# A change to a kernel

A Trainium2 kernel in raw Bass. Each change is traced through the code before it is run; then its result is given, and at the end why.

## The inputs

From the reference program:

~~~python
kernel_name = 'mk_macaron_d2_jaxref_r8_85de09'
~~~

The reference program's inputs, by name, type and shape:

~~~text
L0_attn_in_features: float32 [4, 512, 128]
L0_attn_q_proj_weight: float32 [128, 128]
L0_attn_k_proj_weight: float32 [128, 128]
L0_attn_v_proj_weight: float32 [128, 128]
L0_attn_o_proj_weight: float32 [128, 128]
L0_ffn_gate_w: float32 [16, 128]
L0_ffn_gate_bias: float32 [16]
L0_ffn_Wg: float32 [16, 64, 128]
L0_ffn_Wu: float32 [16, 64, 128]
L0_ffn_Wd: float32 [16, 128, 64]
L0_ffn_Ws_g: float32 [128, 128]
L0_ffn_Ws_u: float32 [128, 128]
L0_ffn_Ws_d: float32 [128, 128]
L1_attn_Wa: float32 [128, 128]
L1_attn_Wx: float32 [128, 128]
L1_attn_ba: float32 [128]
L1_attn_bx: float32 [128]
L1_attn_Lam: float32 [128]
L1_ffn_wg: float32 [128, 8]
L1_ffn_w1: float32 [8, 128, 512]
L1_ffn_b1: float32 [8, 512]
L1_ffn_w2: float32 [8, 512, 128]
L1_ffn_b2: float32 [8, 128]
~~~

## The kernel

This version passes the check below. Parts that the changes do not touch are left out, as marked.

~~~python
from contextlib import ExitStack
import concourse.bass as bass
from concourse import mybir
F32 = mybir.dt.float32
F32R = mybir.dt.float32r
BF16 = mybir.dt.bfloat16
U32 = mybir.dt.uint32
ALU = mybir.AluOpType
ACT = mybir.ActivationFunctionType
X = mybir.AxisListType.X
XY = mybir.AxisListType.XY
P = 128
B, S = 4, 512
TB = S // P
NT = B * TB
E0, I0, G0, TOPG, TOPK = 16, 64, 4, 2, 4
NH, DH = 16, 8
HG = NH // 4
E1, H1 = 8, 512
CAP = B * S // E1
HC = H1 // P
R_TOK, R_GATE, R_MEAN, R_RSTD, ROW = P, P + 1, P + 2, P + 3, P + 4
EPS = 1e-5
BIG = 1e30
C_ID, C_TRI, C_MASK, C_MG, C_NI8, C_E256, C_CQ, C_CK, C_KB, C_TOK = 0, 128, 256, 384, 416, 424, 432, 433, 434, 435
C_N = C_TOK + NT
# ... lines 27 to 32 stand in the diff
Q_UNITS = ([(0, 0, 4, P)] + [(1, h, 2, 2 * P) for h in (0, 2)] + [(2, h, 1, 3 * P) for h in range(4)] +
           [(3, h, 1, 4 * P) for h in range(4)])
K_UNITS = ([(0, h, 1, 4 * P) for h in range(4)] + [(1, h, 1, 3 * P) for h in range(4)] +
           [(2, h, 2, 2 * P) for h in (0, 2)] + [(3, 0, 4, P)])
UN = len(K_UNITS)
K_LAST = [max(n for n, u in enumerate(K_UNITS) if u[0] == k) for k in range(TB)]
def build(nc, x_in, wup, wdn, proj, w1, w2, vecs, bias0, b2, consts, out):
    ctx = ExitStack()
    with ctx:
        def sb(name, shape, dt=F32):
            return ctx.enter_context(nc.sbuf_tensor(name, shape, dt))
        def sem(name):
            return ctx.enter_context(nc.semaphore(name))
        xs = sb("xs", [P, NT, ROW])
        xn = sb("xn", [P, NT, P])
        stats = sb("stats", [P, 2, TB, 6])
        veps = sb("veps", [P, 2, TB])
        mhalf = sb("mhalf", [P, TB])
        xh = [sb(f"xh{i}", [P, S], F32R) for i in range(3)]
        xl = [sb(f"xl{i}", [P, S], F32R) for i in range(3)]
        cst = sb("cst", [P, C_N])
        identb = sb("identb", [P, P], BF16)
        maskb = sb("maskb", [P, P], BF16)
        trib = sb("trib", [P, P], BF16)
        onesb = sb("onesb", [P, P], BF16)
        mgb = sb("mgb", [P, 32], BF16)
        arena_f = sb("arena_f", [P, 8192])
        arena_r = sb("arena_r", [P, 8192], F32R)
        stage = arena_f[:, 0:4096]
        wuh = sb("wuh", [P, W_N], F32R)
        wul = sb("wul", [P, W_N], F32R)
        wds = sb("wds", [P, 9, P])
        pjh = sb("pjh", [P, PJ_N], F32R)
        pjl = sb("pjl", [P, PJ_N], F32R)
        w1h, w1l = arena_r[:, 0:4096], arena_r[:, 4096:8192]
        w2s = arena_f[:, 4096:8192].rearrange("p (c m) -> p c m", m=P)
        vec = sb("vec", [P, V_B1 + E1 * HC])
        b0s = sb("b0s", [P, E0])
# ... lines 71 to 91 left out
              for i in range(2)]
        mpad = [sb(f"mpad{i}", [P, TB, P]) for i in range(2)]
        pt = [arena_f[:, S * i:S * i + S] for i in range(8)]
        pair = sb("pair", [P, 2048])
        ots = [pair[:, S * i:S * i + S] for i in range(2)]
        orec = sb("orec", [P, TB, 4])
        oh_, ol_ = sb("oh_", [P, S], F32R), sb("ol_", [P, S], F32R)
        otok = [pair[:, 1024 + S * i:1024 + S * i + S].rearrange("p (t h c) -> p t h c", t=TB, h=NH) for i in range(2)]
        lg, ex, wt, we = (sb(n, [P, TB, E1]) for n in ("lg", "ex", "wt", "we"))
        t4 = sb("t4", [P, 7, TB])
        ohb = sb("ohb", [P, NT, E1], BF16)
        idx_s, idx_t = sb("idx_s", [P, NT], U32), sb("idx_t", [P, NT], U32)
        xd = sb("xd", [P, NT, ROW])
        xe = [sil[:, i, 0:CAP].rearrange("p (t d) -> p t d", d=P) for i in range(2)]
        dh, dl = ([x[i][:, 0:CAP] for i in range(2)] for x in (xh, xl))
        hT = [pair[:, 1024 * i:1024 * i + 1024].rearrange("p (c t) -> p c t", c=HC) for i in range(2)]
        eos = [act[:, i, 0:CAP].rearrange("p (t d) -> p t d", d=P) for i in range(2)]
        empty = sb("empty", [P, ROW])
        rr, ii = arena_f[:, 0:2048], arena_f[:, 2048:4096]
        xf = sb("xf", [P, B * S])
        aa = xn[:, :, :].rearrange("p t d -> p (t d)")
        c8, one = sb("c8", [P, 1]), sb("one", [P, 1])
        ps = ctx.enter_context(nc.psum_tensor("ps", [P, 8, 512], F32))
        GU = [ps[:, 2 * i:2 * i + 2, :] for i in range(2)]
        TRB = [ps[:, 4 + i, :] for i in range(2)]
        YB = ps[:, 6, :]
        MB = ps[:, 7, :]
        SL = [ps[:, i, :] for i in range(6)]
        disp = [nc.dram_tensor(f"disp{m}", (E1 * CAP, ROW), F32, kind="Internal").ap() for m in range(2)]
        x_mid = nc.dram_tensor("x_mid", (B * S, P), F32, kind="Internal").ap()
        tok_out = [x_mid, out]
        ident = cst[:, C_ID:C_ID + P]
# ... lines 124 to 129 stand in the diff
        presets = sem("presets")
        pool_own = sem("pool_own")
        w_hi, w_lo = sem("w_hi"), sem("w_lo")
        dve = sem("dve")
        ln_stat, ln_rstd, ln_xn = sem("ln_stat"), sem("ln_rstd"), sem("ln_xn")
        xt_hi, xt_lo = sem("xt_hi"), sem("xt_lo")
        misc, misc_free = sem("misc"), sem("misc_free")
        up_done, silu_done, mul_done, cw_done = sem("up_done"), sem("silu_done"), sem("mul_done"), sem("cw_done")
        tr_done, at_done, dn_done, y_read = sem("tr_done"), sem("at_done"), sem("dn_done"), sem("y_read")
        routed, sig_done = sem("routed"), sem("sig_done")
        p1_done, p2_done, pv_done = sem("p1_done"), sem("p2_done"), sem("pv_done")
        max_done, exp_done, tri_done, pv_read = sem("max_done"), sem("exp_done"), sem("tri_done"), sem("pv_read")
        kz_in = [sem(f"kz_in{i}") for i in range(3)]
        x_att = sem("x_att")
        o_hi, o_lo = sem("o_hi"), sem("o_lo")
        lg_sub, lg_exp = sem("lg_sub"), sem("lg_exp")
        oh_done, idx_done, scat = sem("oh_done"), sem("idx_done"), sem("scat")
        in_xd = [sem(f"in_xd{e}") for e in range(E1)]
        d_hi, up1, ha, hb, dn1, eo_done = (sem(n) for n in ("d_hi", "up1", "ha", "hb", "dn1", "eo_done"))
        eo_out = [sem(f"eo_out{i}") for i in range(2)]
        gat = [sem(f"gat{b}") for b in range(B)]
        eo_idx, xe_done, kept = sem("eo_idx"), sem("xe_done"), sem("kept")
        rg_mm, rg_sig, rg_a, rg_a2, rg_sq, rg_y = (sem(n) for n in ("rg_mm", "rg_sig", "rg_a", "rg_a2", "rg_sq", "rg_y"))
        lam_abs, lam_exp, lam_done = sem("lam_abs"), sem("lam_exp"), sem("lam_done")
        NG, NU, NF = B * HG, UN * B * HG, 3 * NT
        P_LAG, V_LAG = 14, 18
        STEPS = range(NU + V_LAG)
        side = {}
        def put(key, i, *op):
            side.setdefault((key, i), []).append(op)
        def front(key, i, st, b, steps):
            for n, name in steps:
# ... lines 162 to 164 left out
        front("pre", 0, ST_F0, 0, L0_FRONT)
        for b in range(1, B):
            front("f0", 3 * TB * (b - 1), ST_F0, b, L0_FRONT)
        for i in range(-30, NU + V_LAG + 20):
            for name, every, shift, count in (("S", UN * HG, -30, B), ("A", UN * HG, -26, B), ("T", UN * HG, -23, B),
# ... lines 170 to 173 left out
                if rest == 0 and 0 <= n < count:
                    if i < 0:
                        put("f0", NF + 2 + i // 2, name, ST_AT, n)
# ... lines 177 to 180 left out
        front("at", NU - 60, ST_F1, 0, [(3 * n, name) for n, (_, name) in enumerate(L0_FRONT)])
        for b in range(1, B):
            front("f1", 3 * TB * (b - 1), ST_F1, b, L0_FRONT)
# ... lines 184 to 194 left out
        for i, (name, b) in enumerate(RG_ORDER):
# ... lines 196 to 201 left out
        KEYS = [("pre", 11), ("f0", NF + 3), ("at", len(STEPS)), ("f1", NF + 3), ("m0", 8), ("rg", len(RG_ORDER)), ("m1", 0)]
# ... lines 203 to 206 left out
        for key, count in KEYS:
            for i in range(count):
# ... lines 209 to 218 left out
                if key in ("f0", "f1"):
                    if i < NF:
                        plan_pe.append(("up", int(key[1]), i))
# ... lines 222 to 226 left out
                    if 0 <= i - P_LAG < NU:
                        slots.append(("P2", i - P_LAG))
                        plan_pe.append(("P2", 0, i - P_LAG))
                    g, n = divmod(i - V_LAG, UN)
                    if i >= V_LAG and n in K_LAST:
                        plan_pe.append(("PV", 0, TB * g + K_LAST.index(n)))
            if key in ("m0", "m1"):
                for e in range(-1, E1 + 1):
                    if e + 1 < E1:
                        use("XT", int(key[1]), e + 1)
                    if 0 <= e < E1:
                        plan_pe.append(("U1", int(key[1]), e))
                    if e >= 1:
                        plan_pe.append(("D1", int(key[1]), e - 1))
        at = {op: i for i, op in enumerate(nmisc)}
        first_rg = at["T", ST_RG, 0]
        ln = {op: i for i, op in enumerate(norms)}
        part = {op: 2 if op[0] == ST_M0 else op[1] % 2 for op in norms}
        C_CASTS = 4 + 3
        PRESETS = 1 + 1 + 2 + 2 + 1
        hi_at = {op: i for i, op in enumerate(op for op in nmisc if op[0] in "TQK")}
        block = ctx.enter_context(nc.Block())
        def tile(st, b, j):
            return xn[:, TB * b + j, :]
        def sum_unit(j):
            return TB * (j // UN) + K_UNITS[j % UN][0]
        def router_tiles(st, b):
            return slice(TB * b, TB * b + TB)
        def router_step(st, b):
            return b if st == ST_M0 else B + b
        @block.sync
        def _(sp):
# ... lines 259 to 266 stand in the diff
            sp.dma_start(b2s[:, :, :], b2.partition_broadcast(P)).then_inc(in_v, 16)
            sp.wait_ge(presets, PRESETS)
# ... lines 269 to 275 stand in the diff
                if g >= 3:
                    sp.wait_ge(p2_done, UN * (g - 2))
                for h in range(4):
                    r = slice(32 * h, 32 * h + 32)
                    sp.dma_start(kz[g % 3][r, h, :].bitcast(F32), krow[g % 2][r, :].bitcast(F32)).then_inc(kz_in[g % 3], 16)
            for g in range(NG):
                key_rows(g)
            sp.wait_ge(pv_done, TB * NG)
            sp.dma_start(stage, w1).then_inc(in_w1, 16)
            sp.dma_start(w2s, w2).then_inc(in_w2, 16)
            def by_token(dram, b):
                return dram[S * b:S * b + S, :].rearrange("(t p) d -> p t d", p=P)
            for m in range(2):
                for b in range(B):
                    if m == 0:
                        sp.wait_ge(y_read, NT + TB * (b + 1))
                    else:
                        sp.wait_ge(misc_free, at["YT", ST_RG, b] + 1)
                    sp.dma_start(by_token(tok_out[m], b), xs[:, TB * b:TB * b + TB, 0:P]).then_inc(kept, 16)
                for e in range(E1):
                    sp.wait_ge(scat, 16 * NT * (m + 1))
                    n = CAP // P
                    sp.dma_start(xd[:, n * e:n * e + n, :],
                                 disp[m][CAP * e:CAP * e + CAP, :].rearrange("(t p) d -> p t d", p=P)).then_inc(in_xd[e], 16)
                for i in range(2):
                    sp.wait_ge(eo_out[i], 16 * NT // 2 * (m + 1))
                if m == 0:
                    for b in range(B):
                        sp.dma_start(xs[:, TB * b:TB * b + TB, 0:P], by_token(x_mid, b)).then_inc(gat[b], 16)
            sp.wait_ge(kept, 16 * 2 * B)
        @block.gpsimd
        def _(pool):
# ... lines 308 to 356 left out
            def besides(key, i):
                for name, st, b in beside(key, i):
                    if name == "S":
                        power(st, b)
                    if name == "D":
                        dispatch(st, b)
                    if name == "E":
                        square(b)
            for key, count in KEYS:
                for i in range(count):
                    besides(key, i)
                    if key in ("f0", "f1") and i < NF:
                        weigh(int(key[1]), i)
                    if key == "at" and 0 <= i - P_LAG < NU:
                        diagonal(i - P_LAG)
                if key == "pre":
                    pool.memset(arena_r[:, 0:6144].bitcast(F32), 0.0).then_inc(presets, 1)
                    pool.memset(arena_f[:, 4096:8192], 0.0).then_inc(pool_own, 1)
                    for i in range(2):
                        pool.memset(mpad[i][:, :, :], 0.0).then_inc(presets, 1)
                    pool.wait_ge(pool_own, 3)
                    for i in range(2):
                        pool.memset(va[i][:, :, :, DH], 1.0).then_inc(presets, 1)
                    pool.memset(onesb[:, :], 1.0).then_inc(presets, 1)
                if key in ("m0", "m1"):
                    collect(int(key[1]))
        @block.scalar
        def _(sc):
            def split_hi(dst, src, wait, value):
                sc.wait_ge(wait, value)
                sc.copy(dst, src).then_inc(w_hi, 1)
            sc.wait_ge(in_c, 16)
# ... lines 389 to 395 stand in the diff
                rows_t = bank(("T", st, b))
                ins = sc.copy(xh[part[st, b]][:, :], rows_t)
                if st == ST_RG:
                    ins = sc.copy(xf[:, S * b:S * b + S], rows_t)
                ins.then_inc(xt_hi, 1)
            def scores(st, b):
                s = 0 if st == ST_F0 else 1
                sc.wait_ge(misc, at["R", st, b] + 1)
                if b or s:
                    sc.wait_ge(routed, B * s + b)
                sc.activation(sig[:, :], MB[:, 0:TB * E0], ACT.Sigmoid).then_inc(misc_free, 1)
            def silu(s, i):
                n = 3 * NT * s + i
                w = 512 if i % 3 < 2 else P
                sc.wait_ge(up_done, n + 1)
                if n >= 2:
                    sc.wait_ge(mul_done, n - 1)
                sc.activation(sil[:, n % 2, 0:w], GU[n % 2][:, 0, 0:w], ACT.Silu).then_inc(silu_done, 1)
            def evac(s, i):
                n = 3 * NT * s + i
                w = 512 if i % 3 < 2 else P
                sc.wait_ge(tr_done, n + 1)
                if n >= 2:
                    sc.wait_ge(dn_done, n - 1)
                sc.copy(actT[:, n % 2, 0:w], TRB[n % 2][:, 0:w]).then_inc(at_done, 1)
            def exp_unit(j):
                _, _, nh, w = K_UNITS[j % UN]
                k = slots.index(("P2", j))
                src = SL[k % 6].rearrange("p (h q) -> p h q", h=nh)[:, :, 0:w]
                sc.wait_ge(p2_done, j + 1)
                if j >= 8:
                    sc.wait_ge(pv_done, sum_unit(j - 8) + 1)
                sc.activation(pt[j % 8][:, 0:nh * w].rearrange("p (h q) -> p h q", h=nh), src, ACT.Exp,
                              scale=DH ** -0.5).then_inc(exp_done, 1)
            def besides(key, i):
                for name, st, n in beside(key, i):
                    op = (name, st, n)
                    if name == "T":
                        hi(st, n)
                    if name == "R":
                        scores(st, n)
                    if name == "V":
                        sc.wait_ge(misc, at[op] + 1)
                        if n == 0:
                            sc.wait_ge(presets, PRESETS)
                        if n >= 2:
                            sc.wait_ge(pv_done, TB * HG * (n - 1))
                        sc.copy(va[n % 2][:, :, :, 0:DH],
                                MB.rearrange("p (t h c) -> p t h c", h=NH, c=DH)).then_inc(misc_free, 1)
                    if name == "Q":
                        sc.wait_ge(misc, at[op] + 1)
                        sc.copy(qkh[:, :], MB).then_inc(xt_hi, 1)
                    if name == "K":
                        sc.wait_ge(misc, at[op] + 1)
                        sc.activation(qkh[:, :], MB, ACT.Identity, bias=cst[:, C_KB:C_KB + 1]).then_inc(xt_hi, 1)
                    if name == "FT":
                        sc.wait_ge(misc, at[op] + 1)
                        sc.copy(oh_[:, :], MB).then_inc(o_hi, 1)
                    if name == "m1":
                        bl = router_tiles(st, n)
                        w = bl.stop - bl.start
                        sc.wait_ge(lg_sub, router_step(st, n) + 1)
                        sc.activation(ex[:, 0:w, :], lg[:, 0:w, :], ACT.Exp).then_inc(lg_exp, 1)
                    if name == "G":
                        sc.wait_ge(rg_mm, n + 1)
                        for k, dst in ((0, rr), (1, ii)):
                            ins = sc.activation(dst[:, S * n:S * n + S], GU[n % 2][:, k, :], ACT.Sigmoid,
                                                bias=vec[:, V_BA + k:V_BA + k + 1])
                        ins.then_inc(rg_sig, 1)
                    if name == "E":
                        sl = slice(S * n, S * n + S)
                        if n == 0:
                            sc.wait_ge(lam_done, 1)
                            sc.wait_ge(rg_sig, B)
                            sc.wait_ge(misc, at["T", ST_RG, B - 1] + 1)
                        sc.activation(aa[:, sl], rr[:, sl], ACT.Exp, scale=c8[:, 0:1]).then_inc(rg_a, 1)
                    if name == "H":
                        sl = slice(S * n, S * n + S)
                        sc.wait_ge(rg_a2, n + 1)
                        sc.activation(rr[:, sl], rr[:, sl], ACT.Sqrt, bias=one[:, 0:1], scale=-1.0).then_inc(rg_sq, 1)
            def sums(g):
                sc.wait_ge(pv_done, TB * g + TB)
                if g >= 2:
                    sc.wait_ge(misc, at["OT", ST_AT, g - 2] + 1)
                sc.copy(ots[g % 2], YB).then_inc(pv_read, 1)
            def moe(m):
                def relu(e):
                    n = E1 * m + e
                    sc.wait_ge(up1, n + 1)
                    if n >= 2:
                        sc.wait_ge(dn1, n - 1)
                    for c in range(2):
                        ins = sc.activation(hT[e % 2][:, c, :], GU[e % 2][:, 0, CAP * c:CAP * c + CAP], ACT.Relu,
                                            bias=vec[:, V_B1 + HC * e + c:V_B1 + HC * e + c + 1])
                    ins.then_inc(ha, 1)
                for e in range(-1, E1):
                    if e + 1 < E1:
                        sc.wait_ge(misc, at["XT", m, e + 1] + 1)
                        sc.copy(dh[(e + 1) % 2][:, :], MB[:, 0:CAP]).then_inc(d_hi, 1)
                    if e >= 0:
                        relu(e)
# ... lines 497 to 507 stand in the diff
                    if key in ("f0", "f1"):
                        if i < NF:
                            silu(int(key[1]), i)
                        if 2 <= i < NF + 2:
                            evac(int(key[1]), i - 2)
                    if key == "at":
                        if 0 <= i - P_LAG < NU:
                            exp_unit(i - P_LAG)
                        if i >= V_LAG and (i - V_LAG) % UN == UN - 1:
                            sums((i - V_LAG) // UN)
                if key in ("m0", "m1"):
                    moe(int(key[1]))
        @block.vector
        def _(v):
            steps = [0]
            def did(ins):
                steps[0] += 1
                ins.then_inc(dve, 1)
            def settle():
                v.wait_ge(dve, steps[0])
            def link(ins):
                did(ins)
                settle()
            v.memset(one[:, :], 1.0).then_inc(c_cast, 1)
            v.memset(msk[:, :, E0:], 2.0 * BIG).then_inc(c_cast, 1)
            v.wait_ge(in_c, 16)
            v.tensor_copy(xs[:, :, R_TOK], cst[:, C_TOK:C_TOK + NT]).then_inc(c_cast, 1)
            def split_lo(dst, src, high, count):
                v.wait_ge(w_hi, count)
                v.tensor_tensor(dst, src, high.bitcast(F32), ALU.subtract).then_inc(w_lo, 1)
            def norm_stats(st, b):
# ... lines 539 to 555 left out
            def half_in(st, b):
                L = ln[st, b]
                v.wait_ge(ln_xn, L + 1)
                sl = slice(TB * b, TB * b + TB)
                did(v.scalar_tensor_tensor(xs[:, sl, 0:P], xn[:, sl, :], 0.5, xs[:, sl, 0:P], ALU.mult, ALU.add))
# ... lines 561 to 585 left out
            def group_scores(st, b):
                v.wait_ge(misc_free, at["R", st, b] + 1)
                link(v.tensor_tensor(sf.rearrange("p (t e) -> p t e", e=E0), sig[:, :].rearrange("p (t e) -> p t e", e=E0),
                                     b0s[:, :].unsqueeze(1).broadcast_to([P, TB, E0]), ALU.add))
# ... lines 590 to 606 left out
            def weights(st, b):
                nb = (0 if st == ST_F0 else B) + b
# ... lines 609 to 618 left out
            def mul(s, i):
                n = 3 * NT * s + i
                w = 512 if i % 3 < 2 else P
                v.wait_ge(silu_done, n + 1)
                if n >= 3:
                    v.wait_ge(tr_done, n - 2)
                v.tensor_tensor(act[:, n % 3, 0:w], sil[:, n % 2, 0:w], GU[n % 2][:, 1, 0:w], ALU.mult).then_inc(mul_done, 1)
            def add_y(s, t):
                v.wait_ge(dn_done, 3 * NT * s + 3 * t + 3)
                v.scalar_tensor_tensor(xs[:, t, 0:P], YB[:, 0:P], 0.5, xs[:, t, 0:P], ALU.mult, ALU.add).then_inc(y_read, 1)
            def max_unit(i):
                g, n = divmod(i, UN)
                q, h0, nh, w = Q_UNITS[n]
                src = SL[slots.index(("P1", i)) % 6].rearrange("p (h k) -> p h k", h=nh)[:, :, 0:w]
                v.wait_ge(p1_done, i + 1)
                if n == 0 and g >= 2:
                    v.wait_ge(misc, at["M", ST_AT, g - 2] + 1)
                dst = mpad[g % 2][:, q, :].rearrange("p (h c) -> p h c", h=4)[:, h0:h0 + nh, 24]
                v.tensor_reduce(dst, src, X, ALU.max, negate=True).then_inc(max_done, 1)
            def rows(name, g, dst, column):
                v.wait_ge(xt_hi, hi_at[name, ST_AT, g] + 1)
                v.scalar_tensor_tensor(dst, qkh[:, :].bitcast(F32), cst[:, column:column + 1], MB,
                                       ALU.mult, ALU.add).then_inc(misc_free, 1)
            def besides(key, i):
                for name, st, n in beside(key, i):
                    op = (name, st, n)
                    if name == "S":
                        if st == ST_F0 and n == 1:
                            v.wait_ge(in_xr, 16)
                        settle_xs(st, n)
                        norm_stats(st, n)
                    if name == "A":
# ... lines 651 to 657 stand in the diff
                    if name == "r1":
                        group_mask()
                    if name == "r2":
                        settle()
                        for t in range(TB):
                            did(v.max(best[:, t, :], msk[:, t, :]))
                    if name == "r3":
                        settle()
                        for t in range(TB):
                            did(v.match_replace(left[:, t, :], best[:, t, :], msk[:, t, :], -2.0 * BIG))
                    if name == "r4":
                        weights(st, n)
                    if name == "m1":
                        first_choice(st, n)
                    if name == "m2":
                        gates(st, n)
                    if name == "m3":
                        positions(st, n)
                    if name == "M":
                        v.wait_ge(misc, at[op] + 1)
                        if n >= 2:
                            v.wait_ge(p2_done, UN * (n - 1))
                        v.tensor_tensor(qaug[n % 2][:, :], qraw[n % 2][:, :].bitcast(F32), MB,
                                        ALU.add).then_inc(misc_free, 1)
                    if name == "Q":
                        if n >= 2:
                            v.wait_ge(p1_done, UN * (n - 1))
                        rows("Q", n, qraw[n % 2][:, :], C_CQ)
                    if name == "K":
                        if n >= 2:
                            v.wait_ge(kz_in[(n - 2) % 3], 64 * ((n - 2) // 3 + 1))
                        rows("K", n, krow[n % 2][:, :], C_CK)
# ... lines 690 to 718 left out
            def settle_xs(st, b):
                if st == ST_AT:
                    v.wait_ge(y_read, TB * (b + 1))
                if st == ST_F1:
# ... lines 723 to 782 left out
                        x = xd[:, CAP // P * e + t, :]
                        ins = v.scalar_tensor_tensor(eos[e % 2][:, t, :], TRB[e % 2][:, P * t:P * t + P],
                                                     x[:, R_GATE:R_MEAN], x[:, 0:P], ALU.mult, ALU.add)
                    ins.then_inc(eo_done, 1)
                def rows_in(e):
                    n = slice(CAP // P * e, CAP // P * (e + 1))
                    v.wait_ge(in_xd[e], 16 * (m + 1))
                    if E1 * m + e >= 2:
                        v.wait_ge(misc, at["XT", m - (e < 2), (e - 2) % E1] + 1)
                    for t in range(CAP // P):
                        x = xd[:, CAP // P * e + t, :]
                        ins = v.tensor_scalar(xe[e % 2][:, t, :], x[:, 0:P], x[:, R_MEAN:R_RSTD], x[:, R_RSTD:ROW],
                                              ALU.subtract, ALU.mult)
                    ins.then_inc(xe_done, 1)
                    v.tensor_copy(idx_t[:, n], xd[:, n, R_TOK]).then_inc(eo_idx, 1)
                    for t in range(CAP // P):
                        x = xd[:, CAP // P * e + t, :]
                        did(v.scalar_tensor_tensor(x[:, 0:P], b2s[:, e, :], x[:, R_GATE:R_MEAN], x[:, 0:P],
                                                   ALU.mult, ALU.add))
                rows_in(0)
                for e in range(-1, E1 + 2):
                    if e + 1 < E1:
                        v.wait_ge(d_hi, E1 * m + e + 2)
                        v.tensor_tensor(dl[(e + 1) % 2][:, :], MB[:, 0:CAP], dh[(e + 1) % 2][:, :].bitcast(F32),
                                        ALU.subtract).then_inc(misc_free, 1)
                    if e + 2 < E1:
                        rows_in(e + 2)
                    if e >= 2:
                        settle()
                        result(e - 2)
                    if 0 <= e < E1:
                        relu(e)
# ... lines 815 to 821 stand in the diff
                v.wait_ge(lam_exp, 1)
                link(v.tensor_scalar(r, u, 2.0, None, ALU.add))
                link(v.reciprocal(r, r))
                link(v.tensor_tensor(z, u, r, ALU.mult))
                link(v.tensor_tensor(z2, z, z, ALU.mult))
                link(v.tensor_scalar(a, z2, 1.0 / 17, 1.0 / 15, ALU.mult, ALU.add))
                for k in (13, 11, 9, 7, 5, 3, 1):
                    link(v.tensor_scalar(a, a, z2, 1.0 / k, ALU.mult, ALU.add))
                link(v.tensor_tensor(a, a, z, ALU.mult))
                link(v.tensor_scalar(q8, neg, 0.0, None, ALU.max))
                link(v.scalar_tensor_tensor(q8, a, 2.0, q8, ALU.mult, ALU.add))
                v.tensor_scalar(c8[:, :], q8, -8.0, None, ALU.mult).then_inc(lam_done, 1)
# ... lines 834 to 843 stand in the diff
                besides("pre", i)
            for key, count in KEYS[1:]:
                for i in range(count):
# ... lines 847 to 858 stand in the diff
                        if i >= 3 and i % 3 == 2:
                            settle()
                            add_y(int(key[1]), i // 3 - 1)
                if key == "m0":
                    softplus()
                if key in ("m0", "m1"):
                    moe(int(key[1]))
        @block.tensor
        def _(pe):
            def three(dst, ah, al, bh, bl, start=True, stop=True):
                pe.matmul(dst, ah, bh, start=start, stop=False)
                pe.matmul(dst, al, bh, start=False, stop=False)
                return pe.matmul(dst, ah, bl, start=False, stop=stop)
            def free_bank(op):
                k = at[op]
                if k == first_rg:
                    pe.wait_ge(eo_done, E1)
                if k >= first_rg + 4 and op[0] != "XT":
                    pe.wait_ge(misc_free, k - 3)
                elif k:
                    pe.wait_ge(misc_free, k)
            def T(st, b):
                L = ln[st, b]
                free_bank(("T", st, b))
                pe.wait_ge(ln_xn, L + 1)
                for j in range(TB):
                    ins = pe.transpose(bank(("T", st, b))[:, P * j:P * j + P], tile(st, b, j), ident)
                ins.then_inc(misc, 1)
            def R(st, b):
                L = ln[st, b]
                free_bank(("R", st, b))
                for j in range(TB):
                    sl = slice(P * j, P * j + P)
                    ins = three(MB[:, E0 * j:E0 * j + E0], xh[part[st, b]][:, sl], xl[part[st, b]][:, sl],
                                wuh[:, W_GATE:W_N], wul[:, W_GATE:W_N])
                ins.then_inc(misc, 1)
            def up(s, i):
                st = ST_F1 if s else ST_F0
# ... lines 897 to 907 left out
                for h in range(2):
                    c = slice(W_UNIT[k] + w * h, W_UNIT[k] + w * h + w)
                    ins = three(GU[n % 2][:, h, 0:w], xh[part[st, b]][:, sl], xl[part[st, b]][:, sl], wuh[:, c], wul[:, c])
# ... lines 911 to 936 left out
            def V(st, b):
                free_bank(("V", st, b))
                for j in range(TB):
                    sl = slice(P * j, P * j + P)
                    ins = three(MB[:, sl], xh[part[st, b]][:, sl], xl[part[st, b]][:, sl], pjh[:, V_OFF:V_OFF + P], pjl[:, V_OFF:V_OFF + P])
                ins.then_inc(misc, 1)
            def QK(name, st, g):
# ... lines 944 to 946 left out
                three(MB, pjh[:, o:o + P], pjl[:, o:o + P], xh[part[st, b]][:, :], xl[part[st, b]][:, :]).then_inc(misc, 1)
# ... lines 948 to 988 left out
            def PV(_, i):
# ... lines 990 to 997 left out
                for n, (tile_, h0, nh, _) in enumerate(K_UNITS):
# ... lines 999 to 1016 left out
            def PO(st, b):
                free_bank(("PO", st, b))
                o = slice(O_OFF, O_OFF + P)
                for j in range(TB):
                    sl = slice(P * j, P * j + P)
                    ins = three(MB[:, sl], oh_[:, sl], ol_[:, sl], pjh[:, o], pjl[:, o])
                ins.then_inc(misc, 1)
            def R1(st, b):
# ... lines 1025 to 1027 left out
                pe.wait_ge(misc_free, at["T", st, tiles.stop // TB - 1] + 1)
                for t in range(tiles.start, tiles.stop):
                    n = part[st, t // TB]
                    sl = slice(P * (t % TB), P * (t % TB) + P)
                    o = E1 * (t - tiles.start)
                    ins = three(bank(("R1", st, b))[:, o:o + E1], xh[n][:, sl], xl[n][:, sl],
                                pjh[:, G_OFF:G_OFF + E1], pjl[:, G_OFF:G_OFF + E1])
                ins.then_inc(misc, 1)
            def C(st, b):
                free_bank(("C", st, b))
                pe.wait_ge(oh_done, router_step(st, b) + 1)
                tiles = router_tiles(st, b)
                w = tiles.stop - tiles.start
                sums = bank(("C", st, b))
                pe.matmul(sums[:, 0:w * E1], trib[:, :], ohb[:, tiles, :].rearrange("p t e -> p (t e)"),
                          start=True, stop=False)
                for t in range(tiles.stop - 1):
                    first = max(t + 1 - tiles.start, 0)
                    ins = pe.matmul(sums[:, first * E1:w * E1], onesb[:, :],
                                    ohb[:, t, :].unsqueeze(1).broadcast_to([P, w - first, E1]),
                                    start=False, stop=(t == tiles.stop - 2))
                ins.then_inc(misc, 1)
            def XT(m, e):
                free_bank(("XT", m, e))
                pe.wait_ge(xe_done, E1 * m + e + 1)
                for t in range(CAP // P):
                    ins = pe.transpose(MB[:, P * t:P * t + P], xe[e % 2][:, t, :], ident)
                ins.then_inc(misc, 1)
            def U1(m, e):
                n = E1 * m + e
                pe.wait_ge(misc_free, at["XT", m, e] + 1)
                if n >= 2:
# ... lines 1060 to 1066 stand in the diff
                                dh[e % 2][:, :], dl[e % 2][:, :])
                ins.then_inc(up1, 1)
            def D1(m, e):
                n = E1 * m + e
                pe.wait_ge(ha, n + 1)
                pe.wait_ge(hb, n + 1)
                if n >= 2:
                    pe.wait_ge(eo_done, n - 1)
                if n == 0:
                    pe.wait_ge(in_w2, 16)
                for t in range(CAP // P):
                    for c in range(HC):
                        ins = pe.matmul(TRB[e % 2][:, P * t:P * t + P], hT[e % 2][:, c, P * t:P * t + P],
                                        w2s[:, HC * e + c, :], start=(c == 0), stop=(c == HC - 1))
                ins.then_inc(dn1, 1)
            def G(st, b):
                pe.wait_ge(misc_free, at["T", ST_RG, b] + 1)
                if b >= 2:
                    pe.wait_ge(rg_sig, b - 1)
                for k, o in ((0, A_OFF), (1, X_OFF)):
                    ins = three(GU[b % 2][:, k, :], pjh[:, o:o + P], pjl[:, o:o + P], xh[part[st, b]][:, :], xl[part[st, b]][:, :])
                ins.then_inc(rg_mm, 1)
            def YT(st, b):
                free_bank(("YT", ST_RG, b))
                pe.wait_ge(rg_y, b + 1)
                for j in range(TB):
                    c = S * b + P * j
                    ins = pe.transpose(bank(("YT", st, b))[:, P * j:P * j + P], rr[:, c:c + P], ident)
                ins.then_inc(misc, 1)
            pe.wait_ge(in_c, 16)
            STEP = {"T": T, "R": R, "up": up, "tr": tr, "y": y, "V": V, "M": M, "P1": P1, "P2": P2, "PV": PV, "OT": OT,
                    "FT": FT, "PO": PO, "R1": R1, "C": C, "XT": XT, "U1": U1, "D1": D1, "G": G, "YT": YT}
            for name, st, n in plan_pe:
                if name == "R" and (st, n) == (ST_F0, 0):
# ... lines 1101 to 1108 stand in the diff
                    QK(name, st, n)
                else:
                    STEP[name](st, n)
def constants(np):
    c = np.zeros((P, C_N), np.float32)
    r = np.arange(P)
    c[:, C_ID:C_ID + P] = np.eye(P)
    c[:, C_TRI:C_TRI + P] = r[:, None] < r[None, :]
    c[:, C_MASK:C_MASK + P] = np.where(r[None, :] > r[:, None], -BIG, 0)
    e = np.arange(G0)
    m = np.stack([e[None, :] > e[:, None], e[None, :] < e[:, None]], 1)
    c[:, C_MG:C_MG + 2 * G0 * G0] = m.reshape(1, -1)
    c[:, C_NI8:C_NI8 + E1] = E1 - np.arange(E1)
    c[:, C_E256:C_E256 + E1] = CAP * np.arange(E1)
    q = r % 32
    c[:, C_CQ] = np.where(q // 8 == 1, -1, 0)
    c[:, C_CK] = np.where(q // 8 == 2, -1, 0) + (q == 24)
    c[:, C_KB] = q == 24
    c[:, C_TOK:C_N] = r[:, None] + P * np.arange(NT)
    return c
def kernel(**inputs):
    import numpy as np
    import concourse.bacc as bacc
    from concourse.bass_utils import run_bass_kernel_spmd as run
    a = {k: np.asarray(v) for k, v in inputs.items()}
    Wg, Wu = (a["L0_ffn_" + k].reshape(E0 * I0, P).T for k in ("Wg", "Wu"))
    half = E0 * I0 // 2
    wup = np.concatenate([Wg[:, :half], Wu[:, :half], Wg[:, half:], Wu[:, half:],
                          a["L0_ffn_Ws_g"].T, a["L0_ffn_Ws_u"].T, a["L0_ffn_gate_w"].T], 1)
    wdn = np.concatenate([a["L0_ffn_Wd"].transpose(0, 2, 1).reshape(E0 * I0, P), a["L0_ffn_Ws_d"].T], 0)
    wdn = wdn.reshape(9, P, P).transpose(1, 0, 2)
    def heads(w):
# ... lines 1141 to 1149 left out
    laid = dict(x_in=a["L0_attn_in_features"].reshape(B * S, P), wup=wup, wdn=wdn, proj=proj, w1=w1, w2=w2,
                vecs=vecs, bias0=a["L0_ffn_gate_bias"], b2=a["L1_ffn_b2"], consts=constants(np))
# ... lines 1152 to 1161 left out
~~~

## The check

Each version is built for the chip and then run in the instruction-level simulator with its race detector on. The run must end, and the outputs must be finite and agree with the reference within bounds. A version can fail by a data race, a semaphore race, a deadlock, NaN or inf, wrong values, a read of memory that it has not written, or a refusal by the build. The simulator fills memory that was never written with NaN and refuses most reads of bytes that still belong to an earlier tile. The race detector takes semaphore waits and drains, with what follows from them, as order. Queue order serves between TensorE's matmuls and transposes, except in the row-tile case below; on another engine it does not order a compute instruction's write after an earlier compute instruction's read, whatever the distance. It also counts as data races, when nothing orders them, two engines on one PSUM bank and 32-partition quadrant, reads included; two matmuls from different row tiles of one tiling mode into one bank and quadrant; and two Pool instructions in which different Q7 cores both read or both write the same 16 partitions, the cores being counted from each operand's start partition. A wait on an engine's compute instruction covers its earlier compute instructions. Most reads of SBUF or PSUM bytes last written under another tensor's name are refused, padding included.

## Change 1, to the kernel above

~~~diff
--- before.py
+++ after.py
@@ -27,6 +27,7 @@
 W_UNIT = (0, 1024, 2048)
 W_GATE = 2304
 W_N = 2320
+W_PARTS = ((2048, 2320), (0, 1024), (1024, 2048))
 Q_OFF, K_OFF, V_OFF, O_OFF, A_OFF, X_OFF, G_OFF, PJ_N = 0, 512, 1024, 1152, 1280, 1408, 1536, 1544
 V_LAM, V_BA, V_BX, V_B1 = 0, 1, 2, 3
 ST_F0, ST_AT, ST_F1, ST_M0, ST_RG, ST_M1 = range(6)
@@ -124,6 +125,8 @@
         def bank(op):
             return MB if at[op] < first_rg or op[0] == "XT" else ps[:, 7 - (at[op] - first_rg) % 4, :]
         in_c, in_x, in_w, in_p, in_v = (sem(n) for n in ("in_c", "in_x", "in_w", "in_p", "in_v"))
+        in_b = sem("in_b")
+        in_wup = [sem(f"in_wup{n}") for n in range(3)]
         in_w1, in_w2, in_xr = sem("in_w1"), sem("in_w2"), sem("in_xr")
         zeroed = sem("zeroed")
         c_cast = sem("c_cast")
@@ -259,8 +262,9 @@
             xv = x_in.rearrange("(t p) d -> p t d", p=P)
             sp.dma_start(xs[:, 0:TB, 0:P], xv[:, 0:TB, :]).then_inc(in_x, 16)
             sp.dma_start(cst[:, :], consts).then_inc(in_c, 16)
-            sp.dma_start(stage[:, 0:W_N], wup).then_inc(in_w, 16)
-            sp.dma_start(b0s[:, :], bias0.partition_broadcast(P)).then_inc(in_v, 16)
+            sp.dma_start(b0s[:, :], bias0.partition_broadcast(P)).then_inc(in_b, 16)
+            for n, (first, end) in enumerate(W_PARTS):
+                sp.dma_start(stage[:, first:end], wup[:, first:end]).then_inc(in_wup[n], 16)
             sp.dma_start(vec[:, :], vecs).then_inc(in_v, 16)
             sp.dma_start(wds[:, :, :], wdn).then_inc(in_p, 16)
             sp.dma_start(xs[:, TB:NT, 0:P], xv[:, TB:NT, :]).then_inc(in_xr, 16)
@@ -269,7 +273,7 @@
             for m in range(2):
                 sp.dma_start(disp[m].rearrange("(t p) d -> p t d", p=P),
                              empty[:, :].unsqueeze(1).broadcast_to([P, NT, ROW])).then_inc(zeroed, 16)
-            sp.wait_ge(w_lo, 1)
+            sp.wait_ge(w_lo, 3)
             sp.dma_start(stage[:, 0:PJ_N], proj).then_inc(in_w, 16)
             def key_rows(g):
                 sp.wait_ge(misc_free, at["K", ST_AT, g] + 1)
@@ -389,7 +393,8 @@
             for d, c in ((identb, C_ID), (maskb, C_MASK), (trib, C_TRI)):
                 sc.copy(d[:, :], cst[:, c:c + P]).then_inc(c_cast, 1)
             sc.copy(mgb[:, :], cst[:, C_MG:C_MG + 32]).then_inc(c_cast, 1)
-            split_hi(wuh[:, :], stage[:, 0:W_N], in_w, 16)
+            for n, (first, end) in enumerate(W_PARTS[:2]):
+                split_hi(wuh[:, first:end], stage[:, first:end], in_wup[n], 16)
             def hi(st, b):
                 L = ln[st, b]
                 sc.wait_ge(misc, at["T", st, b] + 1)
@@ -497,11 +502,14 @@
             for key, count in KEYS:
                 for i in range(count):
                     besides(key, i)
+                    if key == "pre" and i == 4:
+                        first, end = W_PARTS[2]
+                        split_hi(wuh[:, first:end], stage[:, first:end], in_wup[2], 16)
                     if key == "at" and i == 8:
                         sc.wait_ge(lam_abs, 1)
                         sc.activation(sp_t[:, 2:3], sp_t[:, 1:2], ACT.Exp, scale=-1.0).then_inc(lam_exp, 1)
                     if key == "f0" and i == 9:
-                        split_hi(pjh[:, :], stage[:, 0:PJ_N], in_w, 32)
+                        split_hi(pjh[:, :], stage[:, 0:PJ_N], in_w, 16)
                     if key == "f1" and i in (20, 23, 26, 29):
                         c = slice(1024 * (i // 3 - 6), 1024 * (i // 3 - 5))
                         split_hi(w1h[:, c], stage[:, c], in_w1, 16)
@@ -651,7 +659,7 @@
                         norm_apply(st, n)
                     if name == "T":
                         lo(st, n)
-                        if st in (ST_F0, ST_F1):
+                        if st in (ST_F0, ST_F1) and (st, n) != (ST_F0, 0):
                             half_in(st, n)
                     if name == "r0":
                         group_scores(st, n)
@@ -815,7 +823,7 @@
             neg, mag, u, r, z, z2, a, q8 = (sp_t[:, n:n + 1] for n in range(8))
             lam = vec[:, V_LAM:V_LAM + 1]
             def magnitude():
-                v.wait_ge(in_v, 48)
+                v.wait_ge(in_v, 32)
                 link(v.tensor_scalar(neg, lam, -1.0, None, ALU.mult))
                 v.tensor_tensor(mag, lam, neg, ALU.max).then_inc(lam_abs, 1)
             def softplus():
@@ -834,10 +842,12 @@
             v.wait_ge(in_x, 16)
             besides("pre", 0)
             besides("pre", 2)
-            besides("pre", 3)
-            split_lo(wul[:, :], stage[:, 0:W_N], wuh[:, :], 1)
-            magnitude()
+            for n, (first, end) in enumerate(W_PARTS):
+                split_lo(wul[:, first:end], stage[:, first:end], wuh[:, first:end], n + 1)
+                if n == 0:
+                    besides("pre", 3)
             v.wait_ge(c_cast, C_CASTS)
+            v.wait_ge(in_b, 16)
             for i in range(4, 11):
                 if i >= 9:
                     mul(0, i - 9)
@@ -847,12 +857,15 @@
                     if key == "at" and i < NU:
                         max_unit(i)
                     besides(key, i)
+                    if key == "f0" and i == 2:
+                        half_in(ST_F0, 0)
+                        magnitude()
                     if key == "f0" and i == 11:
-                        split_lo(pjl[:, :], stage[:, 0:PJ_N], pjh[:, :], 2)
+                        split_lo(pjl[:, :], stage[:, 0:PJ_N], pjh[:, :], 4)
                     if key == "f1" and i in (21, 24, 27, 30):
                         n = i // 3 - 7
                         c = slice(1024 * n, 1024 * n + 1024)
-                        split_lo(w1l[:, c], stage[:, c], w1h[:, c], 3 + n)
+                        split_lo(w1l[:, c], stage[:, c], w1h[:, c], 5 + n)
                     if key in ("f0", "f1"):
                         if i < NF and (key, i) not in (("f0", 0), ("f0", 1)):
                             mul(int(key[1]), i)
@@ -1060,7 +1073,7 @@
                     pe.wait_ge(ha, n - 1)
                     pe.wait_ge(hb, n - 1)
                 if n == 0:
-                    pe.wait_ge(w_lo, 6)
+                    pe.wait_ge(w_lo, 8)
                 for c in range(HC):
                     o = slice(H1 * e + P * c, H1 * e + P * c + P)
                     ins = three(GU[e % 2][:, c // 2, CAP * (c % 2):CAP * (c % 2) + CAP], w1h[:, o], w1l[:, o],
@@ -1101,8 +1114,10 @@
                     pe.wait_ge(w_lo, 1)
                 if name == "y" and (st, n) == (0, 0):
                     pe.wait_ge(in_p, 16)
+                if name == "up" and st == 0 and n < 2:
+                    pe.wait_ge(w_lo, 2 + n)
                 if name == "V" and n == 0:
-                    pe.wait_ge(w_lo, 2)
+                    pe.wait_ge(w_lo, 4)
                     pe.wait_ge(c_cast, C_CASTS)
                     pe.wait_ge(presets, PRESETS)
                 if name in ("Q", "K"):
~~~

### Trace

1. The hunks, in order.
- `W_PARTS` names three column ranges: 2048:2320, 0:1024, 1024:2048.
- New semaphores: `in_b` and `in_wup[0..2]`.
- SP: `wup` loads as three DMAs into `stage`. `b0s` moves from `in_v` to `in_b`.
- SP: the `proj` load into `stage[:, 0:PJ_N]` waits `w_lo` 3, not 1.
- ScalarE: `split_hi` of parts 0 and 1 comes early, part 2 in "pre" at i == 4. The `pjh` split waits `in_w` 16, not 32.
- DVE: `half_in(ST_F0, 0)` leaves the T step. `magnitude` waits `in_v` 32.
- DVE: three `split_lo` calls with `besides("pre", 3)` after the first, then a wait on `in_b`. `half_in` and `magnitude` run in "f0" at i == 2.
- DVE: `w_hi` counts move to 4 and 5 + n.
- PE: `w_lo` 8 in U1, 4 in V, and 2 + n before the first two `up`.

2. Do the parts cover the weights once? 272 + 1024 + 1024 = 2320 = `W_N`, with no overlap. Each DMA reads `wup[:, first:end]` and writes the same columns of `stage`, 128 partitions on both sides, all fp32. Each has its own semaphore, so no wait at 16 can be met by pieces of another load, which is the hazard the Trainium skill's DMA page describes for loads in flight on one semaphore. The engine operands are plain column slices at 4-byte offsets, legal for ScalarE and DVE. The printed semaphores number under a hundred, against the 256 on the core, of which some are reserved. Closed.

3. Counts on `w_hi`. ScalarE increments it for part 0 (1), part 1 (2), part 2 (3), `pjh` (4), and four `w1h` chunks (5 to 8). DVE waits `n + 1` = 1, 2, 3, then 4, then 5 + n = 5..8 with n = i // 3 - 7 for i = 21, 24, 27, 30, giving n = 0..3. Each wait is the increment of exactly the slice that is read. Likewise `w_lo` reaches 3 after the wup parts, 4 after `pjl`, 8 after `w1l`. V waits 4 and U1 waits 8. They match.

4. PE reads. R reads columns `W_GATE:W_N` = 2304:2320, in part 0; the existing wait is `w_lo` 1, the part 0 split. The `up` code takes `c = slice(W_UNIT[k] + w * h, ...)`. The line setting k is left out, but the widths (512, 512, 128 by i % 3) fit `W_UNIT` = 0, 1024, 2048 in order. Unit 0 reads 0:1024 and needs part 1, so `w_lo` 2; `2 + n` with n = 0 gives 2. Unit 1 reads 1024:2048, needs part 2, and n = 1 gives 3. Unit 2 reads 2048:2304, already covered. Later tiles come after those waits on the same queue. `w_lo` n implies that DVE passed `w_hi` n, so both `wuh` and `wul` are covered. Closed.

5. Is there a cycle through part 2? DVE's third `split_lo` waits `w_hi` 3, which ScalarE gives only after its `besides("pre", 0..4)`. `L0_FRONT` is left out, so the cases are taken in turn. If T sits at 3 and R at 4, ScalarE's `hi` waits for T on PE, which waits `ln_xn` from the DVE step at 2, already issued. `scores` at 4 waits for R; R needs `w_lo` 1 (first split), `xl` from DVE's `lo`, and a `misc_free` that the T step provides. DVE's `besides("pre", 3)` runs after split 0 and before splits 1 and 2, so `lo` is issued before DVE stops on `w_hi` 3. Split 1 needs only `w_hi` 2, issued by ScalarE before any besides. If R sits later, ScalarE reaches part 2 sooner still. `scores` for st 0, b 0 has no `routed` wait. If R sat at 4 and all three splits stood before `besides("pre", 3)`, the cycle T, `lo`, R, `scores`, part 2 would exist; the line `if n == 0: besides("pre", 3)` breaks it.

6. The start of the FFN. DVE's `mul(0, 0)` in pre waits `silu_done` 1, which ScalarE issues in f0 at i = 0 after `up(0, 0)`. That up waits `w_lo` 2, already issued by DVE ahead of i = 4. `mul(0, 1)` needs `up(0, 1)` and `w_lo` 3, also ahead. No wait points forward to the moved `half_in` or `magnitude`: `half_in` only increments `dve`, through `did`, and `magnitude` feeds `lam_abs`, first awaited in "at" at i = 8.

7. Overwriting `stage`. SP issues `proj` into columns 0:1544 after `w_lo` 3. That covers all DVE reads of `stage`; each split waited the matching `w_hi`, so the ScalarE reads are ordered too. Waiting only for 1 would have raced; 3 does not. `in_w` now has `proj` as its only printed increment in this phase, so 16 is the full count, and `split_hi(pjh...)` at f0 i == 9 waits 16. The DMA needs nothing from f0, so it cannot stall that wait. Closed.

8. `b0s`, `vec`, `b2s`. Formerly `in_v` 48 covered all three before the r0 read of `b0s`. Now `group_scores` reads `b0s` only from "pre" i ≥ 4 on, after `v.wait_ge(in_b, 16)`. `in_v` keeps two loads, `vec` and `b2s`, and 32 is their sum, so partial counts cannot satisfy it. `magnitude` reads `vec` after it, DVE's later `b2s` reads follow in its stream, and ScalarE's printed `vec` readers come after `lam_abs`. Closed for the printed lines; Pool's lines 308 to 356 are left out.

9. `half_in(ST_F0, 0)` at f0 i == 2 updates `xs[:, 0:4, 0:P]` from `xn`. Is it still before every consumer? The first `add_y` is at i = 5: `i >= 3 and i % 3 == 2` gives t = 5 // 3 - 1 = 0. A `settle()` stands directly before it and covers the write; `magnitude` settles as well. At i = 2 itself the add is excluded by i >= 3. Thus 0.5·xn lands once, before the y terms, and the T step skips it for `(ST_F0, 0)` only, so it is neither lost nor doubled.

10. Write after read around that move. The norm's reads of `xs` precede `half_in`, which still waits `ln_xn` L + 1; a wait on an instruction covers the earlier ones. Its read of `xn` must precede the next write of batch 0's `xn`, by the ST_AT norm. `settle_xs` for ST_AT waits `y_read` 4, an increment of DVE's own later `add_y`, so `half_in` is covered. The f0 front for b = 1 uses tiles 4:8, disjoint. PE's transpose only reads `xn`. Closed.

11. `magnitude` in a new place: `link` waits `dve` at the running Python count, so the shift in numbering follows. Extra settling only adds order. `sp_t` has its one printed reader on another engine, ScalarE's exp, behind `lam_abs`.

12. Weighing. Nothing printed gives a missing order, a wrong count or a cycle. The riskiest access is the third split, since `w_hi` 3 sits behind ScalarE's step 4; `if n == 0: besides("pre", 3)` closes it. The `proj` overwrite is closed by `sp.wait_ge(w_lo, 3)`, and the moved `half_in` by the `settle()` before `add_y`. What remains is left-out code that might use `in_v`, `in_w` or `xs`. The forecast is a pass.

Verdict before the run: it passes the check (chance of passing: 91 in 100).

### Result

The version passed the check.

## Why change 1 passed

A near version failed with a data race:

~~~text
RaceCondition: Single-core race (core 0)
READ(b0s) without proper synchronization with prior op WRITE(b0s) that updates in_v to 16, but this READ only waited on in_v >= 0. The prior op is SDMA packets on HWDGE queue of SP (qSPDynamicHW) engines 0,1,2,3,4,5,6,7,8,9,10,11,12,13,14,15 (#5 on engine 0).
Prior Instruction I-57 :  SP DMACopy out=[dt.float32@b0s_set:[[16, 128], [1, 16]]] in=[dt.float32@in_bias0_set:[[0, 128], [1, 16]]] queue=qSPDynamicHW mode=Copy oob_is_err=True cce_op=AluOpType.bypass single_packet=False ant_dge_precooked=True  update:S[in_v]+=16
[cut]
~~~

From that version to this one:

~~~diff
--- before.py
+++ after.py
@@ -126,4 +126,5 @@
             return MB if at[op] < first_rg or op[0] == "XT" else ps[:, 7 - (at[op] - first_rg) % 4, :]
         in_c, in_x, in_w, in_p, in_v = (sem(n) for n in ("in_c", "in_x", "in_w", "in_p", "in_v"))
+        in_b = sem("in_b")
         in_wup = [sem(f"in_wup{n}") for n in range(3)]
         in_w1, in_w2, in_xr = sem("in_w1"), sem("in_w2"), sem("in_xr")
@@ -262,7 +263,7 @@
             sp.dma_start(xs[:, 0:TB, 0:P], xv[:, 0:TB, :]).then_inc(in_x, 16)
             sp.dma_start(cst[:, :], consts).then_inc(in_c, 16)
+            sp.dma_start(b0s[:, :], bias0.partition_broadcast(P)).then_inc(in_b, 16)
             for n, (first, end) in enumerate(W_PARTS):
                 sp.dma_start(stage[:, first:end], wup[:, first:end]).then_inc(in_wup[n], 16)
-            sp.dma_start(b0s[:, :], bias0.partition_broadcast(P)).then_inc(in_v, 16)
             sp.dma_start(vec[:, :], vecs).then_inc(in_v, 16)
             sp.dma_start(wds[:, :, :], wdn).then_inc(in_p, 16)
@@ -823,5 +824,5 @@
             lam = vec[:, V_LAM:V_LAM + 1]
             def magnitude():
-                v.wait_ge(in_v, 48)
+                v.wait_ge(in_v, 32)
                 link(v.tensor_scalar(neg, lam, -1.0, None, ALU.mult))
                 v.tensor_tensor(mag, lam, neg, ALU.max).then_inc(lam_abs, 1)
@@ -847,4 +848,5 @@
                     besides("pre", 3)
             v.wait_ge(c_cast, C_CASTS)
+            v.wait_ge(in_b, 16)
             for i in range(4, 11):
                 if i >= 9:
~~~

The change takes the wait `in_v` 48 out of the path before the first router step, because `magnitude()` moves to "f0" at i == 2. That wait had also covered the load of `b0s`, which `group_scores` reads on VectorE during the first router steps.

In the near version `b0s` still signalled `in_v`, and nothing before the read waited for it: the message says the read "only waited on in_v >= 0" after the SP write I-57 that "updates in_v to 16".

This version gives the load its own semaphore, `.then_inc(in_b, 16)`, and VectorE executes `v.wait_ge(in_b, 16)` before `for i in range(4, 11)`, ahead of the r0 step. `in_v` then counts `vec` and `b2s` only, so 32 is its full total.

The rule comes from the message: a read of what a load on SP's queue writes needs a wait from which that load's completion follows. The DMA skill page agrees that data has landed only at the full 16, and that loads in flight together on one semaphore can fill each other's count, so a wait meant for one of them alone needs that load's own semaphore; the former wait for the full total of 48 was sound as well.

The three weight parts hold likewise: own `in_wup` semaphores, `w_lo` 3 before `proj` overwrites `stage`, and `besides("pre", 3)` before the splits of parts 1 and 2.

On a chip. No chip run of this version is shown, and a pass in the simulator leaves that open.

The trace in hindsight. The forecast was right. Step 8 decided it: it found that `in_v` 48 formerly covered `b0s` and that `in_b` 16 now stands before the read; the near run confirms that risk.



Step 12 ranked the third split as riskiest, while the near run broke on `b0s`. Step 4 rested on left-out lines for k, step 5 on the unprinted `L0_FRONT`, and step 8 left Pool's lines open. The pass settles these for the simulator: no cycle and no unordered read was reported.

To carry over. When a change moves or delays a wait on a semaphore shared by several DMA loads, list every load that the wait covered and check that each first reader still waits for its own load's full count.
